# A change to a kernel

A Trainium2 kernel in raw Bass. Each change is traced through the code before it is run; then its result is given, and at the end why.

## The inputs

From the reference program:

~~~python
kernel_name = 'mk_decoder_preln_d1_seqx_r8_5c9738'
~~~

The reference program's inputs, by name, type and shape:

~~~text
x: float32 [4, 512, 128]
ctx_1024: float32 [4, 77, 128]
L0_attn_Wu: float32 [256, 128]
L0_attn_bu: float32 [256]
L0_attn_Wv: float32 [256, 128]
L0_attn_bv: float32 [256]
L0_attn_Wo: float32 [128, 256]
L0_attn_bo: float32 [128]
L0_attn_zero: float32 [8, 1]
L0_attn_pos: float32 [8, 255]
L0_xattn_Wq: float32 [128, 16, 64]
L0_xattn_Wk: float32 [128, 16, 64]
L0_xattn_Wv: float32 [128, 16, 64]
L0_xattn_Wo: float32 [16, 64, 128]
L0_xattn_proj: float32 [128, 64]
L0_ffn_router_w: float32 [8, 128]
L0_ffn_w_gate: float32 [8, 256, 128]
L0_ffn_w_up: float32 [8, 256, 128]
L0_ffn_w_down: float32 [8, 128, 256]
~~~

## The kernel

This version passes the check below. Parts that the changes do not touch are left out, as marked.

~~~python
import concourse.bass as bass
from concourse import mybir
from contextlib import ExitStack
F32 = mybir.dt.float32
F32R = mybir.dt.float32r
BF16 = mybir.dt.bfloat16
I32 = mybir.dt.int32
U32 = mybir.dt.uint32
ALU = mybir.AluOpType
ACT = mybir.ActivationFunctionType
AX = mybir.AxisListType
P = 128
NB = 4
POS = 512
# ... lines 15 to 19 left out
H, DH, M = 16, 64, 128
HA = P + 2
G = 4
NG = H // G
UNITS = H // 2
LAG = 3
E, HID = 8, 256
TOKENS = NB * POS
TOPK = 2
CAP = TOKENS
ROW = P + 2
PAD_ROW = E * CAP
BLOCKS = 40
RING = 8
EARLY = 2 * RING
LATE = BLOCKS - EARLY
EBITS = 3
LN_EPS = 1e-5
RMS_EPS = 1e-8
RELU_EPS = 1e-3
RATIO = float(M) ** -0.5
NO_DEST = TOPK * TOKENS
def decoder_kernel(nc, x, ctxT, wuv, bu, bv, woaT, bo, coef, wkv, wqo, projT, router, wgu, wd,
                   out, xs, ys):
    with ExitStack() as ctx:
        def sb(name, shape, dt=F32, stack=ctx):
            return stack.enter_context(nc.sbuf_tensor(name, shape, dt))
# ... lines 47 to 52 stand in the diff
        feat_lo = sb("feat_lo", [P, H * M], F32R)
        kvw_sb = sb("kvw_sb", [P, NB, H * HA])
        router_sb = sb("router_sb", [P, E])
        outT = sb("outT", [P, POS])
        y2 = sb("y2", [P, TPB, P])
        ident = sb("ident", [P, P])
        stats = sb("stats", [P, TILES, 6])
        moments = sb("moments", [P, TILES, 2])
        moments_b = sb("moments_b", [P, TPB, 2])
        rstd = sb("rstd", [P, TPB])
        l_max = sb("l_max", [P, TPB])
        var_eps = sb("var_eps", [P, TPB])
        p_mhalf = sb("p_mhalf", [P, TILES])
        iota_e = sb("iota_e", [P, E])
        tri = sb("tri", [P, E, E])
        before = sb("before", [P, P], BF16)
        ones_bf = sb("ones_bf", [P, P], BF16)
        dest = sb("dest", [P, NB, TOPK, TPB], I32)
        seq = sb("seq", [1, LATE])
        pad_row = sb("pad_row", [P, ROW])
        base = sb("base", [P, E])
        table = sb("table", [1, BLOCKS], I32)
        word_of = sb("word_of", [1, BLOCKS // RING], I32)
        shifts = sb("shifts", [1, BLOCKS // RING, RING])
        with ExitStack() as first:
            def sa(name, shape, dt=F32):
# ... lines 79 to 85 stand in the diff
            o_lo = sa("o_lo", [P, 2, POS], F32R)
            projT_sb = sa("projT_sb", [DH, M])
            wkv_sb = sa("wkv_sb", [P, H, P])
            wqo_sb = sa("wqo_sb", [P, H, P])
            wvo_hi = sa("wvo_hi", [P, H * P], F32R)
            wvo_lo = sa("wvo_lo", [P, H * P], F32R)
            ctxT_sb = sa("ctxT_sb", [P, NB * CTX])
            ctxT_hi = sa("ctxT_hi", [P, NB * CTX], F32R)
            ctxT_lo = sa("ctxT_lo", [P, NB * CTX], F32R)
            kp = sa("kp", [CTX, 2, G * M])
            vw = sa("vw", [CTX, 2, G, HA])
            wuv_hi = sa("wuv_hi", [P, 2 * D1], F32R)
            wuv_lo = sa("wuv_lo", [P, 2 * D1], F32R)
            woa_sb = sa("woa_sb", [P, 2, P])
            bias_v = sa("bias_v", [P, 2])
            bias_u = sa("bias_u", [P, 2])
            coef_sb = sa("coef_sb", [P, 2, NB])
            xn = sa("xn", [P, TPB, P])
            xnT_hi = sa("xnT_hi", [P, POS], F32R)
            xnT_lo = sa("xnT_lo", [P, POS], F32R)
            v_hist = sa("v_hist", [P, NB, 2, POS])
            u_sb = sa("u_sb", [P, 2, POS])
            ln1 = sa("ln1", [P, 9, TILES])
# ... lines 109 to 118 stand in the diff
        l_exp = sb("l_exp", [P, TPB, E])
        l_sum = sb("l_sum", [P, TPB])
        prob = sb("prob", [P, TPB, E])
        top_v = sb("top_v", [P, TPB, 8])
        top_i = sb("top_i", [P, TPB, 8], U32)
        top_f = sb("top_f", [P, TPB, TOPK])
        chosen = sb("chosen", [P, TPB, TOPK, E])
        taken = sb("taken", [P, TPB, E], BF16)
        w_sum = sb("w_sum", [P, TPB])
        slot_e = sb("slot_e", [P, TPB, E])
        slot_k = sb("slot_k", [P, TPB, TOPK, E])
        slot_f = sb("slot_f", [P, TPB, TOPK])
        slot_i = sb("slot_i", [P, TPB, TOPK], I32)
        t_cnt = sb("t_cnt", [1, E], I32)
        t_nb = sb("t_nb", [1, E])
        t_prod = sb("t_prod", [1, E, E])
        t_end = sb("t_end", [1, E])
        t_start = sb("t_start", [1, E])
        t_val = sb("t_val", [1, E])
        t_ge = sb("t_ge", [1, 2, LATE, E])
        t_oh = sb("t_oh", [1, LATE, E])
        t_mul = sb("t_mul", [1, 2, LATE, E])
        t_sum = sb("t_sum", [1, 3, LATE])
        t_tmp = sb("t_tmp", [1, E])
        t_used = sb("t_used", [1, E])
        with ExitStack() as second:
            def sc(name, shape, dt=F32):
                return sb(name, shape, dt, second)
# ... lines 147 to 162 stand in the diff
        num = ctx.enter_context(nc.psum_tensor("num", [P, TPB, POS], F32))
        bank += [num[:, i, :] for i in range(4)]
        bank += [ctx.enter_context(nc.psum_tensor(f"bank{i}", [P, POS], F32)) for i in (6, 7)]
        bank = [b if i in (2, 3, 4, 5) else b[:, :] for i, b in enumerate(bank)]
        uv_bank, kv_bank, ks_bank, o_bank, t_bank = bank[0:2], bank[2:4], bank[4:6], bank[6], bank[7]
        fold_bank = uv_bank + ks_bank
        z_bank = bank[0:2]
# ... lines 170 to 177 stand in the diff
        stats_done = sem("stats_done")
        moments_done = sem("moments_done")
        ln1_step = sem("ln1_step")
        ctx_hi_done, ctx_lo_done = sem("ctx_hi_done"), sem("ctx_lo_done")
        wuv_hi_done, wuv_lo_done = sem("wuv_hi_done"), sem("wuv_lo_done")
        wk_full, wk_hi_done, wk_lo_done = sem("wk_full"), sem("wk_hi_done"), sem("wk_lo_done")
        wvo_full, wvo_hi_done, wvo_lo_done = sem("wvo_full"), sem("wvo_hi_done"), sem("wvo_lo_done")
        wq_full, wq_hi_done, wq_lo_done = sem("wq_full"), sem("wq_hi_done"), sem("wq_lo_done")
        woa_split = sem("woa_split")
        xn_done, shortcut_done = sem("xn_done"), sem("shortcut_done")
        xnT_hi_done = sem("xnT_hi_done")
        uv_full, uv_evac = sem("uv_full"), sem("uv_evac")
        kp_full, kp_done, vw_full, vw_done = sem("kp_full"), sem("kp_done"), sem("vw_full"), sem("vw_done")
        ks_full, ks_free = sem("ks_full"), sem("ks_free")
        t_full, t_free = sem("t_full"), sem("t_free")
        conv_step, o_prod, o_hi_done, o_lo_done = sem("conv_step"), sem("o_prod"), sem("o_hi_done"), sem("o_lo_done")
        o_full, outT_done = sem("o_full"), sem("outT_done")
        ln2_stats, ln2_moments, ln2_step, y2_done, y2T_hi_done = map(sem, ("ln2_stats", "ln2_moments", "ln2_step", "y2_done", "y2T_hi_done"))
        z_full, relu_done, q_done = map(sem, ("z_full", "relu_done", "q_done"))
        num_done, rden_done, att_done = sem("num_done"), sem("rden_done"), sem("att_done")
        tb_full = sem("tb_full")
        ln3_stats, ln3_moments, ln3_step, y3_done, y3T_done, y3_twice = map(
            sem, ("ln3_stats", "ln3_moments", "ln3_step", "y3_done", "y3T_done", "y3_twice"))
# ... lines 201 to 212 stand in the diff
        add_step = sem("add_step")
        stored = sem("stored")
        block = ctx.enter_context(nc.Block())
        def t_job(kind, n):
            order = [("xn", 0)]
            for m in range(1, NB):
                order += [("xn", m), ("out", m - 1), ("y2", m - 1)]
            order += [("out", NB - 1), ("y2", NB - 1)]
            return order.index((kind, n))
        def split_matmul(ps, a_hi, a_lo, b_hi, b_lo, start=True, stop=True):
            nc.tensor.matmul(ps, a_hi, b_hi, start=start, stop=False)
            nc.tensor.matmul(ps, a_hi, b_lo, start=False, stop=False)
            return nc.tensor.matmul(ps, a_lo, b_hi, start=False, stop=stop)
        def batch(t, n):
            return t[:, n, :] if isinstance(n, int) else t[:, bass.ds(n, 1), :].rearrange("p a c -> p (a c)")
        def tile_of(n, t):
            return X[:, TPB * n + t, :] if isinstance(n, int) else \
                X[:, bass.ds(n * TPB + t, 1), :].rearrange("p a c -> p (a c)")
        xs_blocks = xs.rearrange("(a p) c -> p a c", p=P)
        x_view = x.rearrange("n (t p) d -> n p t d", p=P)
        out_view = out.rearrange("n (t p) d -> n p t d", p=P)
        ys_view = ys.rearrange("(k n t p) d -> k n p t d", k=TOPK, n=NB, p=P)
# ... lines 235 to 242 stand in the diff
        DVE_ROUTE = (3, 4, 5, 5, 6, 6, 7, 7, 9, 9)
        ACT_Y3 = 6
        ACT_EXP = 8
        PE_Y3, PE_LOGITS, PE_RANKS = 6, 7, 12
        ROUTE_STEPS = 24
        TAKEN_STEP = 16
        FILLS = 3 * 16
        ROWS_EARLY, WORDS_EARLY, ROWS_LATE, WORDS_LATE = 21, 24, 50, 53
        LN1_STEPS = 10
        gu_bank, tx_bank, th_bank, dn_bank = bank[0:2], bank[2], bank[3:5], bank[5]
        def wait_past(eng, semaphore, value):
            if not isinstance(value, int) or value > 0:
                eng.wait_ge(semaphore, value)
        def over_batches(eng, body, end):
            body(0, None)
            with eng.Fori(1, NB - 1) as n:
                body(n, n - 1)
            body(NB - 1, NB - 2)
            end()
        def wait_alone(eng, semaphore, value):
            eng.wait_ge(semaphore, value)
            if not isinstance(value, int):
                eng.sem_inc(waits_passed, 1)
        def pipeline(eng, stages, window=None, beside=None, late=None):
            depth = max(lag for lag, _ in stages)
            def tick(i, j):
                for lag, fn in stages:
                    s = i * RING + (j - lag)
                    if not isinstance(s, int) or 0 <= s < BLOCKS:
                        fn(s, (j - lag) % RING, i + (j - lag) // RING, *((j - lag,) if window else ()))
            for i in range(EARLY // RING):
                if window:
                    window(i)
                for j in range(RING):
                    tick(i, j)
                    for step in (beside or {}).get(i * RING + j, ()):
                        step()
            if late:
                late()
            with eng.Fori(EARLY // RING, BLOCKS // RING) as i:
                if window:
                    window(i)
                for j in range(RING):
                    tick(i, j)
            if window:
                window(BLOCKS // RING)
            for j in range(depth):
                tick(BLOCKS // RING, j)
        @block.sync
        def _(sp):
            sp.dma_start(projT_sb[:, :], projT).then_inc(ld_proj, 16)
            for g in range(NG):
                sp.dma_start(wkv_sb[:, G * g:G * (g + 1), :], wkv[:, G * g:G * (g + 1), :]).then_inc(ld_wkv[g], 16)
            sp.dma_start(ctxT_sb[:, :], ctxT).then_inc(ld_ctx, 16)
            sp.dma_start(wqo_sb[:, :, :], wqo).then_inc(ld_wqo, 16)
            sp.dma_start(wuv_sb, wuv).then_inc(ld_wuv, 16)
            for dst, src in ((bias_v[:, :], bv), (bias_u[:, :], bu), (bias_o[:, :], bo), (coef_sb[:, :, :], coef)):
                sp.dma_start(dst, src).then_inc(ld_small, 16)
            sp.dma_start(router_sb[:, :], router).then_inc(ld_small, 16)
            sp.dma_start(woa_sb[:, :, :], woaT).then_inc(ld_woa, 16)
            sp.wait_ge(consts, CONSTS)
            for a in range(0, FILL_ROWS, 43):
                sp.dma_start(xs_blocks[:, a:a + 43, :],
                             pad_row[:, :].unsqueeze(1).broadcast_to([P, 43, ROW])).then_inc(filled, 16)
# ... lines 307 to 317 stand in the diff
            def load_block(s, j, reused):
                row = sp.value_load(table[0:1, bass.ds(s, 1)], min_val=0, max_val=PAD_ROW)
                if reused:
                    sp.wait_ge(tx_full, s - RING + 1)
                    sp.wait_ge(meta_done, s - RING + 1)
                sp.dma_start(xb[:, j, :], xs[bass.ds(row, P), :]).then_inc(ld_xb[j], 16)
            for j in range(RING):
                load_block(j, j, False)
            for s in range(RING, EARLY):
                load_block(s, s % RING, True)
            sp.wait_ge(table_step, ROWS_LATE)
            sp.wait_ge(sent, 16 * TOPK * TPB * NB)
            with sp.Fori(EARLY // RING, BLOCKS // RING) as i:
                for j in range(RING):
                    load_block(i * RING + j, j, True)
            for j in range(RING):
                sp.wait_ge(y_sent[j], 16 * BLOCKS // RING)
            for n in range(NB):
                for k in range(TOPK):
                    sp.dma_start(y_back[:, k, n, :].rearrange("p (t c) -> p t c", t=TPB),
                                 ys_view[k, n, :, :, :]).then_inc(ld_y[n], 16)
            for n in range(NB):
                sp.wait_ge(add_step, 2 * (n + 1))
                sp.dma_start(out_view[n, :, :, :], X[:, TPB * n:TPB * (n + 1), :]).then_inc(stored, 16)
            sp.wait_ge(stored, 16 * NB)
        @block.gpsimd
        def _(pool):
# ... lines 345 to 398 left out
            def split(dst_hi, dst_lo, src, done, count):
                g.tensor_copy(dst_hi, src).then_inc(done, 1)
                pool.wait_ge(done, count + 1)
                g.tensor_tensor(dst_lo, src, dst_hi, ALU.subtract).then_inc(done, 1)
            pool.wait_ge(ld_woa, 16)
# ... lines 404 to 411 left out
            for n in range(NB):
# ... lines 413 to 419 left out
                if n + 1 < NB:
                    pool.wait_ge(t_full, t_job("xn", n) + 1)
                    for t in range(TPB * (n + 1), TPB * (n + 2)):
                        g.tensor_scalar(xn[:, t % TPB, :], X[:, t, :], moments[:, t, 0:1], ln1[:, SCALE, t:t + 1],
                                        ALU.subtract, ALU.mult).then_inc(xn_done, 1)
                if n:
                    ln2(n - 1)
                    pool.wait_ge(ln2_step, 2 * n)
                    for t in range(TPB):
                        g.tensor_scalar(y2[:, t, :], X[:, TPB * (n - 1) + t, :], moments_b[:, t, 0:1], rstd[:, t:t + 1],
                                        ALU.subtract, ALU.mult).then_inc(y2_done, 1)
                pool.wait_ge(o_hi_done, n + 1)
                g.tensor_tensor(o_lo[:, :, :], acc[:, n % 2, :, :], o_hi[:, :, :], ALU.subtract).then_inc(o_lo_done, 1)
# ... lines 433 to 442 left out
            def batch4(t, m):
                return t[:, m:m + 1, :, :] if isinstance(m, int) else t[:, bass.ds(m, 1), :, :]
            def scatter(m, t):
# ... lines 446 to 450 left out
                for k in range(TOPK):
                    g.indirect_dma_start(
                        out=xs, out_offset=bass.IndirectOffsetOnAxis(ap=slot_i[:, t, k:k + 1], axis=0),
                        in_=rows[:, k, t, :], in_offset=None).then_inc(sent, 16)
            def attention(n, m):
                for k in range(H):
                    if m is None and k == POOL_LN2:
                        ln2(NB - 1)
                    if m is not None and k == POOL_NORM:
                        third_norm(m)
                    for t in range(TPB):
                        if m is not None and k == SCATTER[t]:
# ... lines 463 to 466 left out
            def take_meta(s, j, turn):
                wait_alone(pool, ld_xb[j], turn * 16 + 16)
                if not isinstance(s, int) or s >= RING:
                    wait_alone(pool, y_sent[j], turn * 16)
                g.tensor_copy(meta[:, j, :], xb[:, j, P:P + 2].bitcast(I32)).then_inc(meta_done, 1)
            def send(s, j, turn):
                wait_alone(pool, yo_done, s + 1)
                g.indirect_dma_start(
                    out=ys, out_offset=bass.IndirectOffsetOnAxis(ap=meta[:, j, 0:1], axis=0),
                    in_=yo[:, j, :], in_offset=None, bounds_check=NO_DEST - 1, oob_is_err=False).then_inc(y_sent[j], 16)
            pipeline(pool, [(0, take_meta), (3, send)],
                     beside={6 + t: [lambda t=t: scatter(NB - 1, t)] for t in range(TPB)})
        @block.scalar
        def _(act):
# ... lines 481 to 484 left out
            def copy(dst, src, **kw):
                return a.activation(dst, src, ACT.Copy, **kw)
            for g in range(NG):
                act.wait_ge(wk_full, g + 1)
                copy(feat_hi[:, POS * g:POS * (g + 1)], fold_bank[g], scale=RATIO).then_inc(wk_hi_done, 1)
            act.wait_ge(ld_ctx, 16)
            copy(ctxT_hi[:, :], ctxT_sb[:, :]).then_inc(ctx_hi_done, 1)
            for g in range(NG):
                act.wait_ge(wvo_full, g + 1)
                copy(wvo_hi[:, POS * g:POS * (g + 1)], fold_bank[g]).then_inc(wvo_hi_done, 1)
            act.wait_ge(ld_wuv, 16)
            copy(wuv_hi[:, :], wuv_sb).then_inc(wuv_hi_done, 1)
            act.wait_ge(ld_small, 16 * 5)
            act.wait_ge(consts, CONSTS)
            def y2T_high(n):
                act.wait_ge(t_full, t_job("y2", n) + 1)
                copy(y2T_hi[:, n, :], t_bank).then_inc(y2T_hi_done, 1)
            def mixer_output(n):
# ... lines 503 to 505 left out
                a.activation(outT[:, :], o_bank, ACT.Identity, bias=bias_o[:, 0:1]).then_inc(outT_done, 1)
            def wq_high(g):
                act.wait_ge(wq_full, g + 1)
                copy(feat_hi[:, POS * g:POS * (g + 1)], uv_bank[g % 2], scale=RATIO).then_inc(wq_hi_done, 1)
            for n in range(NB):
                def values(i):
# ... lines 512 to 515 left out
                    copy(vw[:, i % 2, :, 0:P], kv_bank[1][0:CTX, :].rearrange("p (h d) -> p h d", h=G)).then_inc(vw_done, 1)
                def keep_kvw(u):
                    act.wait_ge(ks_full, UNITS * n + u + 1)
                    copy(kvw_sb[:, n, 2 * HA * u:2 * HA * (u + 1)], ks_bank[u % 2][:, 0:2 * HA]).then_inc(ks_free, 1)
# ... lines 520 to 523 left out
                copy(xnT_hi[:, :], t_bank).then_inc(xnT_hi_done, 1)
# ... lines 525 to 547 left out
                    y2T_high(n - 1)
                act.wait_ge(o_prod, n + 1)
                if n:
                    act.wait_ge(o_full, n)
                copy(o_hi[:, :, :], acc[:, n % 2, :, :]).then_inc(o_hi_done, 1)
            wq_high(2)
            wq_high(3)
            a.preload_act_table(ACT.Exp)
            act.wait_ge(ks_free, UNITS * NB)
            act.wait_ge(wq_lo_done, NG)
            def turned_rows(m):
                act.wait_ge(tb_full, m + 1)
                copy(y3T[:, :], t_bank).then_inc(y3T_done, 1)
            def second_rows(m):
                act.wait_ge(y3_done, m * TPB + TPB)
                copy(rows[:, 1, :, 0:P], rows[:, 0, :, 0:P]).then_inc(y3_twice, 1)
            def exponentials(m):
                act.wait_ge(route, m * ROUTE_STEPS + 3)
                a.activation(l_exp[:, :, :], l_sub[:, :, :], ACT.Exp).then_inc(exp_done, 1)
            def attention(n, m):
                for k in range(H):
                    f = n * H + k
                    act.wait_ge(z_full, f + 1)
                    wait_past(act, q_done, f - 1)
                    a.activation(relu_z[:, k % 2, :], z_bank[k % 2], ACT.Relu).then_inc(relu_done, 1)
# ... lines 573 to 583 stand in the diff
                        y2T_high(NB - 1)
                    if m is not None and k == ACT_Y3:
                        turned_rows(m)
                        second_rows(m)
                    if m is not None and k == ACT_EXP:
# ... lines 589 to 609 stand in the diff
        @block.vector
        def _(dve):
            v = nc.vector
            def lo(dst, src, hi, scale=1.0, op=ALU.mult):
                return v.scalar_tensor_tensor(dst, src, scale, hi, op, ALU.subtract)
            def first_moments(n):
                dve.wait_ge(ld_x[n], 16)
                for t in range(TPB * n, TPB * (n + 1)):
                    v.bn_stats(stats[:, t, :], X[:, t, :]).then_inc(stats_done, 1)
                dve.wait_ge(stats_done, TPB * (n + 1))
                for t in range(TPB * n, TPB * (n + 1)):
                    v.bn_aggr(moments[:, t, :], stats[:, t, :]).then_inc(moments_done, 1)
            def wk_low(g):
                dve.wait_ge(wk_hi_done, g + 1)
                part = slice(POS * g, POS * (g + 1))
                lo(feat_lo[:, part], fold_bank[g], feat_hi[:, part], RATIO).then_inc(wk_lo_done, 1)
            def wvo_low(g):
                dve.wait_ge(wvo_hi_done, g + 1)
                part = slice(POS * g, POS * (g + 1))
                lo(wvo_lo[:, part], fold_bank[g], wvo_hi[:, part]).then_inc(wvo_lo_done, 1)
            first_moments(0)
            wk_low(0)
            wk_low(1)
            first_moments(1)
            wk_low(2)
            wk_low(3)
            dve.wait_ge(ctx_hi_done, 1)
            lo(ctxT_lo[:, :], ctxT_sb[:, :], ctxT_hi[:, :]).then_inc(ctx_lo_done, 1)
# ... lines 638 to 644 left out
            lo(wuv_lo[:, :], wuv_sb, wuv_hi[:, :]).then_inc(wuv_lo_done, 1)
            dve.wait_ge(ln1_step, LN1_STEPS + 2)
            for t in range(TPB):
                v.tensor_scalar(xn[:, t, :], X[:, t, :], moments[:, t, 0:1], ln1[:, SCALE, t:t + 1],
                                ALU.subtract, ALU.mult).then_inc(xn_done, 1)
# ... lines 650 to 653 left out
            def residual(n):
                dve.wait_ge(t_full, t_job("out", n) + 1)
                dve.wait_ge(shortcut_done, TPB * (n + 1))
                part = X[:, TPB * n:TPB * (n + 1), :].rearrange("p t c -> p (t c)")
                v.tensor_tensor(part, part, t_bank, ALU.add).then_inc(t_free, 1)
# ... lines 659 to 664 left out
            def second_norm(n):
                dve.wait_ge(ln2_step, 2 * (n + 1))
                for t in range(TPB):
                    v.tensor_scalar(y2[:, t, :], X[:, TPB * n + t, :], moments_b[:, t, 0:1], rstd[:, t:t + 1],
                                    ALU.subtract, ALU.mult).then_inc(y2_done, 1)
            def y2T_low(n):
                dve.wait_ge(y2T_hi_done, n + 1)
                lo(y2T_lo[:, n, :], t_bank, y2T_hi[:, n, :]).then_inc(t_free, 1)
            def wq_low(g):
                dve.wait_ge(wq_hi_done, g + 1)
                part = slice(POS * g, POS * (g + 1))
                lo(feat_lo[:, part], uv_bank[g % 2], feat_hi[:, part], RATIO).then_inc(wq_lo_done, 1)
            for n in range(NB):
# ... lines 678 to 693 left out
                lo(xnT_lo[:, :], t_bank, xnT_hi[:, :]).then_inc(t_free, 1)
# ... lines 695 to 731 left out
            def blocks_table(first, count):
# ... lines 733 to 742 left out
                if not early:
                    tstep(lambda: v.tensor_tensor(t_nb[o, :], t_nb[o, :], t_used[o, :], ALU.subtract))
                tstep(lambda: v.tensor_tensor(t_prod[o, :, :], tri[o, :, :], t_nb[o, :].unsqueeze(1).broadcast_to([1, E, E]), ALU.mult))
                tstep(lambda: v.tensor_reduce(t_end[o, :], t_prod[o, :, :], AX.X, ALU.add))
                tstep(lambda: v.tensor_tensor(t_start[o, :], t_end[o, :], t_nb[o, :], ALU.subtract))
                if not early:
                    tstep(lambda: v.tensor_tensor(t_tmp[o, :], t_start[o, :], t_used[o, :], ALU.subtract))
# ... lines 750 to 757 left out
                tstep(lambda: v.tensor_tensor(oh, ge[:, 0, :, :], ge[:, 1, :, :], ALU.subtract))
# ... lines 759 to 773 left out
                if early:
                    tstep(lambda: v.tensor_scalar(t_tmp[o, :], t_end[o, :], float(EARLY), None, ALU.min))
                    tstep(lambda: v.tensor_scalar(t_nb[o, :], t_start[o, :], float(EARLY), None, ALU.min), False)
                    tstep(lambda: v.tensor_tensor(t_used[o, :], t_tmp[o, :], t_nb[o, :], ALU.subtract))
# ... lines 778 to 795 left out
            def third_norm(m):
                dve.wait_ge(ln3_step, m * 2 + 2)
                for t in range(TPB):
                    v.tensor_scalar(rows[:, 0, t, 0:P], tile_of(m, t), moments_b[:, t, 0:1], rstd[:, t:t + 1],
                                    ALU.subtract, ALU.mult).then_inc(y3_done, 1)
            def routing(m):
# ... lines 802 to 808 left out
                def softmax_start():
                    dve.wait_ge(logits_full, m + 1)
                    step(lambda: v.tensor_reduce(l_max[:, :], logits, AX.X, ALU.max), False)
                    step(lambda: v.tensor_tensor(l_sub[:, :, :], logits, over(l_max[:, :], 2, e3), ALU.subtract))
# ... lines 813 to 829 left out
                    step(lambda: v.tensor_tensor(taken[:, :, :], chosen[:, :, 0, :], chosen[:, :, 1, :], ALU.add))
                    step(lambda: v.tensor_tensor(w_sum[:, :], top_v[:, :, 0], top_v[:, :, 1], ALU.add), False)
                def weights():
                    step(lambda: v.reciprocal(w_sum[:, :], w_sum[:, :]))
                    step(lambda: v.tensor_tensor(rows[:, :, :, P + 1].rearrange("p k t -> p t k"), top_v[:, :, 0:TOPK],
                                                 over(w_sum[:, :], 2, kk), ALU.mult))
                def slots():
                    dve.wait_ge(rank_full, m + 1)
                    step(lambda: v.tensor_tensor(slot_e[:, :, :], rank, over(base[:, :], 1, e3), ALU.add), False)
                    step(lambda: v.tensor_tensor(slot_k[:, :, :, :], chosen[:, :, :, :], over(slot_e[:, :, :], 2, ke), ALU.mult))
                def places():
                    step(lambda: v.tensor_reduce(slot_f[:, :, :], slot_k[:, :, :, :], AX.X, ALU.add))
                    step(lambda: v.tensor_tensor(base[:, :], base[:, :], total, ALU.add), False)
                    step(lambda: v.tensor_copy(slot_i[:, :, :], slot_f[:, :, :]))
                    assert count[0] == ROUTE_STEPS, count[0]
                return [softmax_start, softmax_sum, softmax_end, top, top_index, choose, take, weights, slots, places]
            def attention(n, m):
                if m is not None:
                    third_moments(m)
                    steps = list(zip(DVE_ROUTE, routing(m), strict=True))
                for k in range(H):
                    if m is None and k == 0:
                        residual(NB - 1)
                    weighted_sum(n, k)
                    if m is None and k == 0:
# ... lines 855 to 865 stand in the diff
                        for at, step in steps:
                            if at == k:
                                step()
                        if isinstance(n, int) and k >= H - 6:
                            i = 5 * (k - (H - 6))
                            table_steps(0, EARLY, i, i + 5)
# ... lines 872 to 888 stand in the diff
                dve.wait_ge(ld_y[n], 16 * TOPK)
                part = X[:, TPB * n:TPB * (n + 1), :].rearrange("p t c -> p (t c)")
                for k in range(TOPK):
                    v.tensor_tensor(part, part, y_back[:, k, n, :], ALU.add).then_inc(add_step, 1)
                    if k == 0:
                        dve.wait_ge(add_step, 2 * n + 1)
        @block.tensor
        def _(pe):
            def transposes(dst, srcs):
                for i, src in enumerate(srcs):
                    last = nc.tensor.transpose(dst[:, P * i:P * (i + 1)], src, ident[:, :])
                return last
            pe.wait_ge(ld_proj, 16)
            def project(ps, w, g):
                for h in range(G * g, G * (g + 1)):
                    last = nc.tensor.matmul(ps[:, M * (h % G):M * (h % G + 1)], w[0:DH, h, :], projT_sb[:, :],
                                            start=True, stop=True)
                return last
            for g in range(NG):
                pe.wait_ge(ld_wkv[g], 16)
                project(fold_bank[g], wkv_sb, g).then_inc(wk_full, 1)
            pe.wait_ge(ld_wqo, 16)
            for g in range(NG):
                pe.wait_ge(wk_lo_done, g + 1)
                for h in range(G * g, G * (g + 1)):
                    last = nc.tensor.matmul(fold_bank[g][:, P * (h % G):P * (h % G + 1)], wkv_sb[DH:P, h, :],
                                            wqo_sb[DH:P, h, :], start=True, stop=True)
                last.then_inc(wvo_full, 1)
            def turn(kind, n):
                if t_job(kind, n):
                    pe.wait_ge(t_free, t_job(kind, n))
            def out_back(n):
                pe.wait_ge(outT_done, n + 1)
                turn("out", n)
                transposes(t_bank, [outT[:, P * t:P * (t + 1)] for t in range(TPB)]).then_inc(t_full, 1)
            def mixer_out(n):
# ... lines 925 to 929 left out
                for j in range(2):
                    last = split_matmul(o_bank, woa_hi[:, j, :], woa_lo[:, j, :], o_hi[:, j, :], o_lo[:, j, :],
                                        start=j == 0, stop=j == 1)
                last.then_inc(o_full, 1)
            def y2_back(n):
                pe.wait_ge(y2_done, TPB * (n + 1))
                turn("y2", n)
                transposes(t_bank, [y2[:, t, :] for t in range(TPB)]).then_inc(t_full, 1)
            for n in range(NB):
                c_hi, c_lo = (c[:, CTX * n:CTX * (n + 1)] for c in (ctxT_hi, ctxT_lo))
                def context(i):
                    f = NG * n + i
                    part = slice(POS * i, POS * (i + 1))
# ... lines 943 to 946 left out
                    split_matmul(kv_bank[0][0:CTX, :], c_hi, c_lo, feat_hi[:, part], feat_lo[:, part]).then_inc(kp_full, 1)
# ... lines 948 to 951 left out
                    split_matmul(kv_bank[1][0:CTX, :], c_hi, c_lo, wvo_hi[:, part], wvo_lo[:, part]).then_inc(vw_full, 1)
                def kvw(u):
# ... lines 954 to 958 left out
                    for i in range(2):
                        h = 2 * (u % 2) + i
                        last = nc.tensor.matmul(ks_bank[u % 2][:, HA * i:HA * (i + 1)], kp[:, (u // 2) % 2, M * h:M * (h + 1)],
                                                vw[:, (u // 2) % 2, h, :], start=True, stop=True)
                    last.then_inc(ks_full, 1)
# ... lines 964 to 969 left out
                turn("xn", n)
# ... lines 971 to 975 left out
                for i in range(4):
# ... lines 977 to 979 left out
                    split_matmul(uv_bank[i % 2], wuv_hi[:, w], wuv_lo[:, w], xnT_hi[:, :], xnT_lo[:, :]).then_inc(uv_full, 1)
# ... lines 981 to 1003 left out
            def features(n, h):
                wait_past(pe, relu_done, n * H + h - 1)
                part = slice(M * h, M * (h + 1))
                split_matmul(z_bank[h % 2], feat_hi[:, part], feat_lo[:, part], batch(y2T_hi, n), batch(y2T_lo, n)
                             ).then_inc(z_full, 1)
            def numerators(n, h):
# ... lines 1010 to 1012 left out
                for t in range(TPB):
                    part = slice(P * t, P * (t + 1))
                    if t % 2 == 0:
                        wait_past(pe, att_done, (f - 2) * TPB + t + 2)
                    nc.tensor.matmul(num[:, 2 * (h % 2) + t // 2, HA * (t % 2):HA * (t % 2 + 1)], q[:, h % 4, part], kvw_h,
# ... lines 1018 to 1021 left out
            def router_logits(m):
                pe.wait_ge(y3T_done, m + 1)
                pe.wait_ge(route, m * ROUTE_STEPS + 1)
                for t in range(TPB):
                    last = nc.tensor.matmul(o_bank[:, E * t:E * (t + 1)], y3T[:, P * t:P * (t + 1)], router_sb[:, :],
                                            start=t == 0, stop=t == TPB - 1, skip_group_check=True)
                last.then_inc(logits_full, 1)
            def ranks(m):
# ... lines 1030 to 1032 left out
                for t in range(TPB):
# ... lines 1034 to 1037 left out
                    last = nc.tensor.matmul(o_bank[:, 128:128 + E], ones_bf[:, :], taken[:, t, :],
                                            start=False, stop=t == TPB - 1, skip_group_check=True)
                last.then_inc(rank_full, 1)
            def attention(n, m):
                for k in range(H):
                    features(n, k)
                    if k >= LAG:
                        numerators(n, k - LAG)
                    elif m is not None:
                        numerators(m, k - LAG + H)
                    if m is None:
                        if k == PE_MIXER:
                            mixer_out(NB - 1)
                        if k == PE_OUT:
                            out_back(NB - 1)
                        if k == PE_Y2:
                            y2_back(NB - 1)
                        if k == H - 1:
                            pe.wait_ge(t_free, 3 * NB)
                    else:
                        if k == PE_Y3:
                            turn_rows(m)
                        if k == PE_LOGITS:
                            router_logits(m)
                        if k == PE_RANKS:
                            ranks(m)
            def last_routing():
                for h in range(H - LAG, H):
                    numerators(NB - 1, h)
# ... lines 1067 to 1099 stand in the diff
                words[:] = [pe.value_load(word_of[0:1, bass.ds(w, 1)]) if not isinstance(w, int) or 0 <= w < BLOCKS // RING
                            else None for w in (i - 1, i)]
            def expert(offset):
                word = words[0] if offset < 0 else words[1]
                return ((word >> (EBITS * (offset % RING))) & (E - 1)).with_bounds(min_val=0, max_val=E - 1)
            def batch_r(t, e):
                return t[:, bass.ds(e, 1), :].rearrange("p a c -> p (a c)")
            pipeline(pe, [(0, turn_x), (1, gate_up), (2, turn_h), (3, down)], load_experts, beside={
                1: [lambda: turn_rows(NB - 1), lambda: router_logits(NB - 1)], 5: [lambda: ranks(NB - 1)]},
                late=lambda: pe.wait_ge(table_step, WORDS_LATE))
def kernel(**inputs):
    import numpy as np
    import concourse.bacc as bacc
    from concourse.bass_utils import run_bass_kernel_spmd
    w = {k.replace("L0_", ""): np.asarray(v) for k, v in inputs.items()}
    coef = np.concatenate([w["attn_zero"], w["attn_pos"][:, :NB - 1]], axis=1)
    arrays = {
        "x": w["x"],
        "ctxT": w["ctx_1024"].transpose(2, 0, 1).reshape(P, NB * CTX),
        "wuv": np.concatenate([w["attn_Wu"].T, w["attn_Wv"].T], axis=1),
        "bu": w["attn_bu"].reshape(2, P).T,
        "bv": w["attn_bv"].reshape(2, P).T,
        "woaT": w["attn_Wo"].T.reshape(2, P, P).transpose(1, 0, 2),
        "bo": w["attn_bo"].reshape(P, 1),
# ... lines 1124 to 1128 left out
        "wgu": np.concatenate([w["ffn_w_gate"].transpose(2, 0, 1), w["ffn_w_up"].transpose(2, 0, 1)], axis=2),
        "wd": w["ffn_w_down"].transpose(2, 0, 1).reshape(2, P, E, P).transpose(1, 2, 0, 3).reshape(P, E, HID),
# ... lines 1131 to 1142 left out
~~~

## The check

Each version is built for the chip and then run in the instruction-level simulator with its race detector on. The run must end, and the outputs must be finite and agree with the reference within bounds. A version can fail by a data race, a semaphore race, a deadlock, NaN or inf, wrong values, a read of memory that it has not written, or a refusal by the build. The simulator fills memory that was never written with NaN and refuses most reads of bytes that still belong to an earlier tile.

## Change 1, to the kernel above

~~~diff
--- before.py
+++ after.py
@@ -47,6 +47,7 @@
         def sem(name):
             return ctx.enter_context(nc.semaphore(name))
         X = sb("X", [P, TILES, P])
+        bias_o = sb("bias_o", [P, 1])
         y2T_hi = sb("y2T_hi", [P, NB, POS], F32R)
         y2T_lo = sb("y2T_lo", [P, NB, POS], F32R)
         feat_hi = sb("feat_hi", [P, H * M], F32R)
@@ -79,7 +80,6 @@
                 return sb(name, shape, dt, first)
             woa_hi = sa("woa_hi", [P, 2, P], F32R)
             woa_lo = sa("woa_lo", [P, 2, P], F32R)
-            bias_o = sa("bias_o", [P, 1])
             acc = sa("acc", [P, 2, 2, POS])
             wuv_sb = acc[:, 1, 0, :]
             o_hi = sa("o_hi", [P, 2, POS], F32R)
@@ -109,10 +109,8 @@
             p_half = sa("p_half", [P, TILES])
             p_mone = sa("p_mone", [P, TILES])
         V_EPS, RSTD, STD, RMS, INV, SCALE, ONE_RSTD, NEG_SHIFT, SHIFT = range(9)
-        wgu_hi = sb("wgu_hi", [P, E, 2 * HID], F32R)
-        wgu_lo = sb("wgu_lo", [P, E, 2 * HID], F32R)
-        wd_hi = sb("wd_hi", [P, E, HID], F32R)
-        wd_lo = sb("wd_lo", [P, E, HID], F32R)
+        wgu_sb = sb("wgu_sb", [P, E, 2 * HID])
+        wd_sb = sb("wd_sb", [P, E, HID])
         rows = sb("rows", [P, TOPK, TPB, ROW])
         y3T = sb("y3T", [P, POS])
         l_sub = sb("l_sub", [P, TPB, E])
@@ -147,16 +145,12 @@
             relu_z = sc("relu_z", [P, 2, POS])
             q = sc("q", [P, 4, POS])
             rden = sc("rden", [P, 2, TPB])
-            wgu_raw = sc("wgu_raw", [P, 2, 2 * HID])
-            wd_raw = sc("wd_raw", [P, 2, HID])
         xb = sb("xb", [P, RING, ROW])
         meta = sb("meta", [P, RING, 2], I32)
-        xT_hi = sb("xT_hi", [P, 2, P], F32R)
-        xT_lo = sb("xT_lo", [P, 2, P], F32R)
+        xT = sb("xT", [P, 2, P])
         silu_g = sb("silu_g", [P, 2, HID])
         hid = sb("hid", [P, 2, HID])
-        hT_hi = sb("hT_hi", [P, 2, HID], F32R)
-        hT_lo = sb("hT_lo", [P, 2, HID], F32R)
+        hT = sb("hT", [P, 2, HID])
         yo = sb("yo", [P, RING, P])
         y_back = sb("y_back", [P, TOPK, NB, POS])
         bank = [ctx.enter_context(nc.psum_tensor(f"bank{i}", [P, POS], F32)) for i in range(2)]
@@ -170,8 +164,7 @@
         ld_x = [sem(f"ld_x{n}") for n in range(NB)]
         ld_proj, ld_wqo, ld_ctx, ld_wuv = map(sem, ("ld_proj", "ld_wqo", "ld_ctx", "ld_wuv"))
         ld_wkv = [sem(f"ld_wkv{g}") for g in range(NG)]
-        ld_small, ld_woa = map(sem, ("ld_small", "ld_woa"))
-        ld_moe = [sem("ld_moe_even"), sem("ld_moe_odd")]
+        ld_small, ld_woa, ld_wgu, ld_wd = map(sem, ("ld_small", "ld_woa", "ld_wgu", "ld_wd"))
         filled = sem("filled")
         waits_passed = sem("waits_passed")
         consts = sem("consts")
@@ -201,12 +194,11 @@
         logits_full, exp_done, rank_full = sem("logits_full"), sem("exp_done"), sem("rank_full")
         route = sem("route")
         dest_done, sent = sem("dest_done"), sem("sent")
-        moe_hi_done, moe_split = sem("moe_hi_done"), sem("moe_split")
         table_step = sem("table_step")
         ld_xb = [sem(f"ld_xb{j}") for j in range(RING)]
-        meta_done, tx_full, xT_hi_done, xT_lo_done = map(sem, ("meta_done", "tx_full", "xT_hi_done", "xT_lo_done"))
+        meta_done, tx_full, xT_done = map(sem, ("meta_done", "tx_full", "xT_done"))
         gu_full, silu_done, hid_done = sem("gu_full"), sem("silu_done"), sem("hid_done")
-        th_full, hT_hi_done, hT_lo_done = sem("th_full"), sem("hT_hi_done"), sem("hT_lo_done")
+        th_full, hT_done = sem("th_full"), sem("hT_done")
         dn_full, yo_done = sem("dn_full"), sem("yo_done")
         y_sent = [sem(f"y_sent{j}") for j in range(RING)]
         ld_y = [sem(f"ld_y{n}") for n in range(NB)]
@@ -235,8 +227,6 @@
         FILL_ROWS = xs_blocks.shape[1]
         CONSTS = 16 + RING
         PE_MIXER, PE_OUT, PE_Y2, ACT_Y2, DVE_Y2, POOL_LN2 = 1, 2, 6, 6, 3, 2
-        SPLIT = (3, 4, 6, 7, 9, 10, 12, 13)
-        DVE_SPLIT = tuple(k - 2 for k in SPLIT)
         POOL_NORM = 3
         SCATTER = (13, 13, 14, 15)
         DVE_NORM = 1
@@ -307,11 +297,9 @@
             sp.wait_ge(wq_lo_done, NG)
             sp.wait_ge(o_full, NB)
             sp.wait_ge(ks_free, UNITS * NB)
-            for e in range(E):
-                if e >= 2:
-                    sp.wait_ge(moe_split, 2 * (e - 1))
-                sp.dma_start(wgu_raw[:, e % 2, :], wgu[:, e, :]).then_inc(ld_moe[e % 2], 16)
-                sp.dma_start(wd_raw[:, e % 2, :], wd[:, e, :]).then_inc(ld_moe[e % 2], 16)
+            sp.dma_start(wd_sb[:, :, :], wd).then_inc(ld_wd, 16)
+            for e in range(0, E, 2):
+                sp.dma_start(wgu_sb[:, e:e + 2, :], wgu[:, e:e + 2, :]).then_inc(ld_wgu, 16)
             sp.wait_ge(table_step, ROWS_EARLY)
             sp.wait_ge(sent, 16 * TOPK * TPB * (NB - 1))
             sp.wait_ge(num_done, NB * H * TPB)
@@ -573,11 +561,6 @@
                     wait_past(act, num_done, (f - 3) * TPB)
                     act.wait_ge(relu_done, f + 1)
                     copy(q[:, k % 4, :], relu_z[:, k % 2, :], bias=RELU_EPS).then_inc(q_done, 1)
-                    if m is None and k in SPLIT:
-                        e = SPLIT.index(k)
-                        act.wait_ge(ld_moe[e % 2], 32 * (e // 2 + 1))
-                        copy(wgu_hi[:, e, :], wgu_raw[:, e % 2, :]).then_inc(moe_hi_done, 1)
-                        copy(wd_hi[:, e, :], wd_raw[:, e % 2, :]).then_inc(moe_hi_done, 1)
                     if m is None and k == PE_MIXER:
                         mixer_output(NB - 1)
                     if m is None and k == ACT_Y2:
@@ -589,21 +572,18 @@
                         exponentials(m)
             over_batches(act, attention, lambda: None)
             a.preload_act_table(ACT.Silu)
-            def x_high(s, j, turn):
+            def keep_xT(s, j, turn):
                 act.wait_ge(tx_full, s + 1)
-                copy(xT_hi[:, j % 2, :], tx_bank[:, 0:P]).then_inc(xT_hi_done, 1)
+                copy(xT[:, j % 2, :], tx_bank[:, 0:P]).then_inc(xT_done, 1)
             def gate(s, j, turn):
                 act.wait_ge(gu_full, s + 1)
                 a.activation(silu_g[:, j % 2, :], gu_bank[j % 2][:, 0:HID], ACT.Silu).then_inc(silu_done, 1)
-            def h_high(s, j, turn):
-                act.wait_ge(th_full, s + 1)
-                copy(hT_hi[:, j % 2, :], th_bank[j % 2][:, 0:HID]).then_inc(hT_hi_done, 1)
             def weigh(s, j, turn):
                 act.wait_ge(dn_full, s + 1)
                 act.wait_ge(meta_done, s + 1)
                 a.activation(yo[:, j, :], dn_bank[:, 0:P], ACT.Copy,
                              scale=meta[:, j, 1:2].bitcast(F32)).then_inc(yo_done, 1)
-            pipeline(act, [(0, x_high), (1, gate), (2, h_high), (3, weigh)], beside={
+            pipeline(act, [(0, keep_xT), (1, gate), (3, weigh)], beside={
                 1: [lambda: turned_rows(NB - 1), lambda: second_rows(NB - 1)],
                 2: [lambda: a.preload_act_table(ACT.Exp), lambda: exponentials(NB - 1),
                     lambda: a.preload_act_table(ACT.Silu)]})
@@ -855,11 +835,6 @@
                         second_norm(NB - 1)
                     if m is None and k == DVE_Y2:
                         y2T_low(NB - 1)
-                    if m is None and k in DVE_SPLIT:
-                        e = DVE_SPLIT.index(k)
-                        dve.wait_ge(moe_hi_done, 2 * e + 2)
-                        v.tensor_tensor(wgu_lo[:, e, :], wgu_raw[:, e % 2, :], wgu_hi[:, e, :], ALU.subtract).then_inc(moe_split, 1)
-                        v.tensor_tensor(wd_lo[:, e, :], wd_raw[:, e % 2, :], wd_hi[:, e, :], ALU.subtract).then_inc(moe_split, 1)
                     if m is not None:
                         if k == DVE_NORM:
                             third_norm(m)
@@ -872,17 +847,14 @@
             def last_routing():
                 third_moments(NB - 1)
             over_batches(dve, attention, last_routing)
-            def x_low(s, j, turn):
-                dve.wait_ge(xT_hi_done, s + 1)
-                lo(xT_lo[:, j % 2, :], tx_bank[:, 0:P], xT_hi[:, j % 2, :]).then_inc(xT_lo_done, 1)
+            def keep_hT(s, j, turn):
+                dve.wait_ge(th_full, s + 1)
+                v.tensor_copy(hT[:, j % 2, :], th_bank[j % 2][:, 0:HID]).then_inc(hT_done, 1)
             def hidden(s, j, turn):
                 dve.wait_ge(silu_done, s + 1)
                 v.tensor_tensor(hid[:, j % 2, :], gu_bank[j % 2][:, HID:2 * HID], silu_g[:, j % 2, :], ALU.mult).then_inc(hid_done, 1)
-            def h_low(s, j, turn):
-                dve.wait_ge(hT_hi_done, s + 1)
-                lo(hT_lo[:, j % 2, :], th_bank[j % 2][:, 0:HID], hT_hi[:, j % 2, :]).then_inc(hT_lo_done, 1)
             part = routing(NB - 1)
-            pipeline(dve, [(0, x_low), (1, hidden), (2, h_low)], beside={
+            pipeline(dve, [(1, hidden), (2, keep_hT)], beside={
                 0: [lambda: third_norm(NB - 1)], 2: part[0:1], 3: part[1:4], 4: part[4:8], 6: part[8:10],
                 **{7 + i: [lambda i=i: table_steps(EARLY, LATE, 8 * i, 8 * i + 8)] for i in range(4)}})
             for n in range(NB):
@@ -1067,33 +1039,32 @@
             over_batches(pe, attention, last_routing)
             pe.wait_ge(table_step, WORDS_EARLY)
             pe.wait_ge(att_done, NB * H * TPB)
-            pe.wait_ge(moe_split, 2 * E)
+            pe.wait_ge(ld_wgu, 16 * E // 2)
+            pe.wait_ge(ld_wd, 16)
             def turn_x(s, j, turn, offset):
                 pe.wait_ge(ld_xb[j], turn * 16 + 16)
-                wait_past(pe, xT_lo_done, s)
+                wait_past(pe, xT_done, s)
                 nc.tensor.transpose(tx_bank[:, 0:P], xb[:, j, 0:P], ident[:, :]).then_inc(tx_full, 1)
             def gate_up(s, j, turn, offset):
                 e = expert(offset)
-                pe.wait_ge(xT_lo_done, s + 1)
+                pe.wait_ge(xT_done, s + 1)
                 if not isinstance(s, int) or s >= 2:
                     pe.wait_ge(hid_done, s - 1)
-                split_matmul(gu_bank[j % 2], xT_hi[:, j % 2, :], xT_lo[:, j % 2, :], batch_r(wgu_hi, e), batch_r(wgu_lo, e)
-                             ).then_inc(gu_full, 1)
+                nc.tensor.matmul(gu_bank[j % 2], xT[:, j % 2, :], batch_r(wgu_sb, e), start=True, stop=True).then_inc(gu_full, 1)
             def turn_h(s, j, turn, offset):
                 pe.wait_ge(hid_done, s + 1)
                 if not isinstance(s, int) or s >= 2:
-                    pe.wait_ge(hT_lo_done, s - 1)
+                    pe.wait_ge(hT_done, s - 1)
                 transposes(th_bank[j % 2], [hid[:, j % 2, P * c:P * (c + 1)] for c in range(2)]).then_inc(th_full, 1)
             def down(s, j, turn, offset):
                 e = expert(offset)
-                pe.wait_ge(hT_lo_done, s + 1)
+                pe.wait_ge(hT_done, s + 1)
                 wait_past(pe, yo_done, s)
                 for c in range(2):
                     part = slice(P * c, P * (c + 1))
-                    last = split_matmul(dn_bank[:, 0:P], hT_hi[:, j % 2, part], hT_lo[:, j % 2, part],
-                                        wd_hi[:, bass.ds(e, 1), part].rearrange("p a c -> p (a c)"),
-                                        wd_lo[:, bass.ds(e, 1), part].rearrange("p a c -> p (a c)"),
-                                        start=c == 0, stop=c == 1)
+                    last = nc.tensor.matmul(dn_bank[:, 0:P], hT[:, j % 2, part],
+                                            wd_sb[:, bass.ds(e, 1), part].rearrange("p a c -> p (a c)"),
+                                            start=c == 0, stop=c == 1)
                 last.then_inc(dn_full, 1)
             words = []
             def load_experts(i):
~~~

### Trace

1. Hunks in order.
 - `bias_o` moves from the `first` stack to the outer one.
 - `wgu_hi/lo` and `wd_hi/lo` become fp32 `wgu_sb` [P,8,512] and `wd_sb` [P,8,256].
 - `wgu_raw` and `wd_raw` go; `xT_hi/lo` become `xT`, and `hT_hi/lo` become `hT`.
 - `ld_moe` becomes `ld_wgu` and `ld_wd`. `moe_hi_done`, `moe_split` and the hi/lo semaphores go; `xT_done` and `hT_done` arrive. `SPLIT` and `DVE_SPLIT` go.
 - SP: one `wd` DMA and four `wgu` DMAs, straight into the final buffers.
 - ACT: split copies removed; stages are now `keep_xT` (0), `gate` (1), `weigh` (3).
 - DVE: split subtracts removed; stages are now `hidden` (1), `keep_hT` (2).
 - PE: waits on `ld_wgu` and `ld_wd`; plain fp32 matmuls.

2. Space. Per partition, the old weights took 16+16+8+8 = 48 KiB; the new ones take 16+8 = 24 KiB. `wgu_raw` and `wd_raw` free 6 KiB, `xT_lo` 1 KiB and `hT_lo` 2 KiB. The outer set grows only by `bias_o`. Totals shrink.

3. What does the DMA now overwrite? `wgu_sb` and `wd_sb` are allocated after the `first` stack closes, so they alias it. Taking `first` in order: `woa_hi/lo` 0–2 KiB, `acc` 2–10, `o_hi` 10–14, `o_lo` 14–18, `projT_sb` 18–18.5, `wkv_sb` 18.5–26.5, `wqo_sb` 26.5–34.5, `wvo_hi` 34.5–42.5, `wvo_lo` 42.5–50.5. So `wgu_sb` covers 0–16 KiB and `wd_sb` 16–24 KiB. Formerly ACT and DVE wrote these bytes late in the first attention batch; now SP does so after `wq_lo_done` NG, `o_full` NB and `ks_free` UNITS*NB.

4. Is every old reader finished by then?
 - `woa`, `o_hi`, `o_lo`: last read by `mixer_out(NB-1)`, whose final matmul raises `o_full` to NB. The Trainium skill's TensorE page says matmuls complete in program order, so the earlier ones are finished too.
 - Those results feed `mixer_out`; its waits are at lines 925 to 929, left out.
 - `wkv_sb` and `projT_sb`: read by the folds. `ks_free` at its total and `wq_lo_done` NG come after the last of them.
 - `bias_o`: `mixer_output(NB-1)` runs on ACT after `o_full`, hence possibly beside the DMA. It now has outer bytes that nothing aliases; this is the reader the wait did not cover, and the move removes it.
 - `ln1` and `p_half` sit far above 24 KiB, beyond both destinations.

5. The buffers after the weights slide down 24 KiB. Do they meet live bytes? `rows` starts at 24 KiB, on the end of `wkv_sb`, then `wqo_sb`. `rows`, `y3T` and the small tables add some 12 KiB, so `relu_z` (4 KiB) lies around 36 KiB and `q` (8 KiB) around 40, over `wvo_hi` and `wvo_lo`. ACT's first `relu_z` write follows `act.wait_ge(ks_free, UNITS * NB)` and `act.wait_ge(wq_lo_done, NG)`. PE's reads of `wvo` feed `vw` and then `ks_full`, so they are over; the folds from `wqo_sb` precede `wq_lo_done`. `acc`, `o_hi` and `o_lo`, possibly still live then, end at 18 KiB. No overlap with a live buffer.

6. Third scope over `second`: `xb` 0–4160 B, `meta` to 4224, `xT` to 5248, `silu_g` to 7296, `hid` to 9344, `hT` to 11392, `yo` to 15488. `second` holds `relu_z` to 4096, `q` to 12288, then `rden`. `xb` loads after SP waits on `num_done` at its total, which ends the `q` readers. `yo` now covers `rden`; its first write comes through `dn_full`, and PE passed `att_done` NB*H*TPB first. Ordered.

7. Load counts. `range(0, E, 2)` gives 4 DMAs, so `ld_wgu` ends at 64, and `16 * E // 2` = 64. `ld_wd` ends at 16. PE waits for each full total, so partial increments cannot satisfy either. Shapes match: [P,2,512] slices, and [P,8,256] for `wd`.

8. Pipeline, `xT`. Block 0: `turn_x(0)` has no bank wait, raises `tx_full` to 1; `keep_xT(0)` copies, `xT_done` = 1; `gate_up(0)` waits 1. `turn_x(1)` waits `xT_done` >= 1, so bank 2 was read first. Does `keep_xT(2)` overwrite slot 0 while `gate_up(0)` reads it? PE issues `gate_up(0)` in tick 1 and `turn_x(2)` in tick 2; `tx_full` = 3 comes from the later instruction, and PE completes in order. The same holds for s = 20 and s = 39.

9. `hid`, `silu_g` and `gu_bank`. `gate_up(s)` waits `hid_done` >= s-1, so `hidden(s-2)` has read the bank and `silu_g`. `hidden(s)` follows `silu_done`, hence `gate_up(s)`, which PE issues after `turn_h(s-2)`; the `hid` slot is free. ACT and DVE read a bank in turn through `silu_done`.

10. `hT`. `turn_h(2)` waits `hT_done` >= 1, so `keep_hT(0)` has read `th_bank[0]`. `keep_hT(2)` needs `th_full` = 3, which follows `down(0)` of tick 3 in PE order. `down(s)` waits `hT_done` >= s+1 and `yo_done` >= s, the latter freeing the single `dn_bank`. `yo` slot reuse still runs through `meta_done` and `take_meta`'s `y_sent` wait.

11. Cycle? In tick t PE needs `xT_done` t, `hid_done` t-2 and t-1, `hT_done` t-2, `yo_done` t-3. All come from blocks already issued to the other engines: `hidden(t-2)` was in DVE's tick t-1, `weigh(t-4)` in ACT's tick t-1. Epilogues have ACT depth 3 and DVE depth 2, so `weigh(39)` and `keep_hT(39)` both run.

12. The removed `x_low(0)` had one side effect: it held DVE at tick 0 until the first `xb` load, and thus until `sent` reached NB-1 batches. Now `third_norm(NB-1)` comes at once and writes `rows[:, 0]`, which batch NB-2's scatter DMAs may be reading. Does anything else hold it? Its printed wait is `ln3_step` m*2+2. For middle batches the same function runs at `k == DVE_NORM` with no pipeline stage ahead of it, so their guard must come through `third_moments` or `ln3_step`, both also used for NB-1. Pool's side of `ln3_step` lies in lines left out, so this remains a small risk. `part` steps begin at tick 2, after `hidden(0)`, which already implies the `xb` load.

13. Operand legality. The fp32 pairs `xT`/`wgu_sb` and `hT`/`wd_sb` are both fp32, as in `router_logits`. N = 512 fills exactly one bank. `down` accumulates with `start` at c = 0 and `stop` at c = 1, with nothing else in bank 5. `tensor_copy` takes one PSUM input to SBUF on DVE. fp32 products need no hi/lo split for accuracy.

14. Weighing. The riskiest new access is the direct load into the bytes of `woa`, `acc` and `o_lo`. `sp.wait_ge(o_full, NB)` closes it, together with `bias_o` leaving that region. The secondary risk is the `rows` write of step 12, whose guard is shared with the middle batches. No printed line yields a fault, so the forecast is that the version will pass.

Verdict before the run: it passes the check (chance of passing: 83 in 100).

### Result

The version passed the check.

## Why change 1 passed

A near version failed with a data race:

~~~text
RaceCondition: Single-core race (core 0)
WRITE(wgu_sb) without proper synchronization with prior op READ(bias_o) which is Activation instruction #101, but this WRITE is only synchronized with Activation instructions through #96. The current op is SDMA packets on HWDGE queue of SP (qSPDynamicHW) engines 0,1,2,3,4,5,6,7,8,9,10,11,12,13,14,15 (#18 on engine 0).
Prior Instruction I-1279 : ACT Activation wait:S[t_full]>=9 out=[dt.float32@outT_set:[[512, 128], [1, 512]]] in=[dt.float32@bank6_set:[[512, 128], [1, 512]], dt.float32@bias_o_set:[[1, 128], [1, 1]], 1, 0] func=ActivationFunctionType.Identity  update:S[outT_done]++1
[cut]
~~~

From that version to this one:

~~~diff
--- before.py
+++ after.py
@@ -48,4 +48,5 @@
             return ctx.enter_context(nc.semaphore(name))
         X = sb("X", [P, TILES, P])
+        bias_o = sb("bias_o", [P, 1])
         y2T_hi = sb("y2T_hi", [P, NB, POS], F32R)
         y2T_lo = sb("y2T_lo", [P, NB, POS], F32R)
@@ -80,5 +81,4 @@
             woa_hi = sa("woa_hi", [P, 2, P], F32R)
             woa_lo = sa("woa_lo", [P, 2, P], F32R)
-            bias_o = sa("bias_o", [P, 1])
             acc = sa("acc", [P, 2, 2, POS])
             wuv_sb = acc[:, 1, 0, :]
~~~

The riskiest spot is the `wgu_sb` DMA that SP now issues into bytes freed by the `first` stack. Its last waits are `sp.wait_ge(o_full, NB)` and `sp.wait_ge(ks_free, UNITS * NB)`. `o_full` is raised by PE when the mixer matmul ends. ACT's `mixer_output(NB - 1)` then reads `o_bank` with `bias=bias_o[:, 0:1]`, after that signal, so no SP wait covers the read.

In the near version `bias_o` followed `woa_hi` and `woa_lo`, at 2 KiB of that region, inside the first 4 KiB that the `e = 0` load of `wgu_sb` writes. The message names this pair: `WRITE(wgu_sb)` against `READ(bias_o)` in Activation #101, with order only through #96.

The line `bias_o = sb("bias_o", [P, 1])` gives it outer bytes that nothing reuses. `woa` and `o_hi`/`o_lo` are safe because their last reader is the matmul behind `o_full`.

Before change 1 the bytes of `bias_o` fell in `wgu_hi[:, 1, :]`, written by ACT at `k == 4` of the first attention batch, after `mixer_output` at `PE_MIXER` = 1, with ACT's own `act.wait_ge(relu_done, f + 1)` passed in between.

The deciding rule, from the code and the message: a wait orders a write only behind the work that precedes the signal. A simulator pass settles nothing about the chip.

The trace in hindsight. Step 4 decided it: it found that the `bias_o` read follows `o_full` and that the move removes the overlap. Step 3 is false in "late in the first attention batch": `SPLIT` starts at `k` = 3 and ends at 13 of 16. The byte sums in steps 2, 3, 5 and 6 recount correctly; the tables before `relu_z` come to 12 KiB exactly.

Step 4 on `acc` rests on left-out lines. Step 12's "their guard must come through" is a guess: `weighted_sum(n, k)` also runs ahead of `third_norm` for the middle batches, and its body is left out. The clean run showed no race on `rows`; which line guards it stays unseen.

To carry over. When a DMA takes over an earlier write into reused SBUF bytes, list every old reader of those bytes and check that each ends before the signal the DMA waits on; a reader that starts on that same signal is not covered.
